# Cross-attention, layer norms and a 4-bit quantized gated feed-forward block

A Trainium2 kernel in raw Bass, and a series of changes to it. Each change is traced through the code, then its result is given.

The kernel cuts 2048 token rows into eight chunks of 256 and runs the feed-forward block of chunk f = c - 1 in slices between the attention steps of chunk c. The Tensor engine does transposes and scores, and runs projections and feed-forward matmuls as three fp16 passes over high and low halves. The Scalar engine writes the high halves, exponentials and Tanh, the Vector engine evicts PSUM and writes the low halves, the Pool engine writes the low half of `hT`, and the Sync engine moves data with DMAs. Every hand-over in the chunk loop is a named semaphore whose count grows through all chunks, so each wait is a formula in the chunk number. For the transposes, `t_at` turns a chunk and a name from the 24 entries of `T_ORDER` into a running ordinal for `tr_done`, `t_hi` and `t_lo`.

## The inputs

The reference program's inputs, by name, type and shape:

~~~text
x: float32 [32, 64, 512]
ctx_4096: float32 [32, 64, 512]
L0_xattn_Wq: float32 [512, 512]
L0_xattn_bq: float32 [512]
L0_xattn_Wk: float32 [512, 512]
L0_xattn_bk: float32 [512]
L0_xattn_Wv: float32 [512, 512]
L0_xattn_bv: float32 [512]
L0_xattn_interference: float32 [16, 4, 4]
L0_xattn_amp: float32 [1]
L0_xattn_Wo: float32 [512, 512]
L0_xattn_bo: float32 [512]
L0_ffn_qweight_gu: uint32 [64, 2752]
L0_ffn_qzeros_gu: uint32 [4, 344]
L0_ffn_scales_gu: float32 [4, 2752]
L0_ffn_g_idx_gu: int32 [512]
L0_ffn_qweight_down: uint32 [172, 512]
L0_ffn_qzeros_down: uint32 [10, 64]
L0_ffn_scales_down: float32 [10, 512]
L0_ffn_g_idx_down: int32 [1376]
~~~

## The kernel

This version passes the check below. Parts that the changes do not touch are left out, as marked.

~~~python
from contextlib import ExitStack
import concourse.bass as bass
from concourse import mybir
P = 128
F32 = mybir.dt.float32
F16 = mybir.dt.float16
I32 = mybir.dt.int32
U32 = mybir.dt.uint32
ALU = mybir.AluOpType
ACT = mybir.ActivationFunctionType
AX_X = mybir.AxisListType.X
ABSMAX = bass.bass_isa.ReduceOp.absmax
BATCH, SEQ, DM = 32, 64, 512
HEADS, SUP, DK = 16, 4, 8
INTER, GROUPS_GU, GROUPS_D = 1376, 4, 10
EPS = 1e-5
KB = DM // P
TOK = 256
TILES = TOK // P
NCHUNK = BATCH * SEQ // TOK
NB = TOK // SEQ
SLOTS = NB * HEADS // 4
FB = (INTER + P - 1) // P
UNITS = (FB + 1) // 2
VROW = 2 * 2 * DK + 1
LN_SCALE = 64.0
P_SCALE = 4096.0
TOP = 14
PASSES = ((0, 0), (0, 1), (1, 0))
OT_STEP = 10
T_ORDER = (["x2T0", "x2T1", "xT0", "xT1"] + [f"pT{s}" for s in range(OT_STEP)] + ["oT0"]
           + [f"pT{s}" for s in range(OT_STEP, SLOTS)] + ["oT1", "cT0", "cT1"])
T_USES = len(T_ORDER)
STEPS = SLOTS + 2
SLICES = 2 * STEPS
def width(block):
    return min(P, INTER - P * block)
def reached(engine, semaphore, value):
    if isinstance(value, int) and value <= 0:
        return
    engine.wait_ge(semaphore, value)
def build(nc, x, ctx_in, Wq, bq, Wk, bk, Wv, bv, interference, amp, Wo, bo,
          qw_gu, qz_gu, sc_gu, gi_gu, qw_d, qz_d, sc_d, gi_d, out):
    with ExitStack() as stack:
        def sb(name, shape, dt):
            return stack.enter_context(nc.sbuf_tensor(name, shape, dt))
        def sem(name):
            return stack.enter_context(nc.semaphore(name))
        WT = sb("WT", [P, 4, 2, KB, DM], F16)
        WGU = sb("WGU", [P, 2, KB, 2 * INTER], F16)
        WD = sb("WD", [P, 2, FB, DM], F16)
# ... lines 52 to 66 left out
        at = [0]
        def carve(nbytes, dt, start=None):
            a = at[0] if start is None else start
            if start is None:
                at[0] += nbytes
            assert a % 4 == 0 and nbytes % 4 == 0 and a + nbytes <= arena_bytes, (a, nbytes)
            v = arena[:, a // 4:(a + nbytes) // 4]
            return v if dt == F32 else v.bitcast(dt)
# ... lines 75 to 108 left out
        wop = [hot_gu, hot_d[:, 0:DM], hot_d[:, DM:2 * DM], carve(2048, F32, so3 + 8192)]
        zint = carve(0 + 2 * INTER * 4, U32, 0)
        dq = [carve(2048, F32, 16384 + 2048 * i) for i in range(4)]
        wint = [carve(2048, U32, 24576 + 2048 * i) for i in range(2)]
        scgu = WD[:, :, :, :].rearrange("p s f n -> p (s f n)").bitcast(F32)[:, 0:2 * INTER]
        zgu = WD[:, :, :, :].rearrange("p s f n -> p (s f n)").bitcast(F32)[:, 2 * INTER:4 * INTER]
        bank = [stack.enter_context(nc.psum_tensor(f"bank{i}", [P, 512], F32)) for i in range(8)]
        SB, TB, JB, GB, UB = bank[0:2], bank[2:4], bank[4:6], bank[6], bank[7]
        MX = small[:, 0:10]
        MR = small[:, 10:20]
        BD = small[:, 20:31]
        PW = small[:, 31:42]
        SC = small[:, 42:53]
        IV = small[:, 53:64]
        KQ, KK, KV, KSM, KWO, KTANH, KH, KY = (small[:, 64 + i:65 + i] for i in range(8))
        T1, T2, T3, T4 = (small[:, 72 + i:73 + i] for i in range(4))
        MASK = small[:, 76:80]
        AMP = small[:, 80:81]
        GID = small[:, 81:82]
        NHALF = small[:, 82:83]
        BQR = small[:, 84:92]
        MXC = small[:, 92:92 + NCHUNK]
        bvx = zd
        S = {n: sem(n) for n in (
            "w_loaded", "wo_permuted", "const_loaded", "ctxm_loaded0", "ctxm_loaded1", "sc_loaded", "qwg_loaded", "qwu_loaded", "qwd_loaded", "gi_loaded",
            "pool_const", "pool_iv", "dve_setup", "t_ready", "fold_done", "fold_evicted", "bias_done", "bias_evicted",
            "max_ready", "max_all", "scale_ready", "whi_done", "wlo_done", "cmax_done",
            "sczu_done", "d_int", "d_sub", "d_w", "d_hi", "d_lo", "prep_done", "zero_done",
            "x_loaded", "ctx_loaded", "k_stacked", "q_stacked", "v_stacked", "y_stored0", "y_stored1",
            "tr_done", "proj_done", "s_done", "pv_done", "wo_done", "g_done", "u_done", "d_done",
            "t_hi", "qk_evicted", "v_hi", "exp_done", "tanh_done", "h_hi",
            "t_lo", "m_hi", "qm_ready", "v_evicted", "v_lo", "max_done", "sub_done", "o_step", "o_ready",
            "x2_part", "x2_ready", "ln_step", "ln_var", "xln_ready", "x2ln_ready", "g_freed", "h_ready", "y_ready",
            "ln_rstd", "h_lo")}
        tile_rows = lambda a: a.rearrange("b s n -> (b s) n").rearrange("(c t p) n -> c p t n", p=P, t=TILES)
        x_d, c_d, y_d = tile_rows(x), tile_rows(ctx_in), tile_rows(out)
        def ap(base, part, nparts, off, dims):
            a = base[part:part + nparts]
            return bass.AP(a.tensor, a.offset + off, [list(a.ap[0])] + [list(d) for d in dims])
        def t_at(c, name):
            if name.startswith("cT") and isinstance(c, int) and c < 0:
                return int(name[2:]) + 1
            if isinstance(c, int) and c == NCHUNK:
                return t_at(c - 1, f"cT{name[-1]}")
            return c * T_USES + T_ORDER.index(name) + 1
        def stack_dmas(e, c, which):
            dst, parts, name, base = ((kstack, (0, 0, 1, 1), "k_stacked", 0) if which == "k" else
                                      (qstack, (0, 1, 0, 1), "q_stacked", 2))
            for G in range(2):
                e.wait_ge(S["qm_ready"], 4 * c + base + G + 1)
                for r, part in enumerate(parts):
                    for a in range(4):
                        e.dma_start(ap(dst, 32 * r, 32, (8 * G + a) * 512, [(4 * 512, 2), (1, 512)]),
                                    ap(masked[:, G], 32 * a, 32, part * 1024, [(512, 2), (1, 512)])
                                    ).then_inc(S[name], 16)
        def v_dmas(e, c):
            for t in range(TILES):
                e.wait_ge(S["v_lo"], 2 * c + t + 1)
                for bb in range(2):
                    for q in range(2):
                        e.dma_start(vv[64 * q:64 * q + 64, 2 * t + bb, q, :, :],
                                    vsb[64 * bb:64 * bb + 64, t, q, :, :]).then_inc(S["v_stacked"], 16)
        def sync_chunk(e, c, first=False, last=False):
            reached(e, S["s_done"], SLOTS * c)
            stack_dmas(e, c, "k")
            reached(e, S["pv_done"], SLOTS * c)
            v_dmas(e, c)
            if not last:
                e.wait_ge(S["tr_done"], t_at(c - 1, "cT1"))
                e.dma_start(cin, c_d[c + 1]).then_inc(S["ctx_loaded"], 16)
            stack_dmas(e, c, "q")
            if not first:
                store(e, c - 1)
            if not last:
                e.wait_ge(S["x2_ready"], 2 * c + 2)
                e.dma_start(xin, x_d[c + 1]).then_inc(S["x_loaded"], 16)
        def store(e, f):
            for t in range(TILES):
                e.wait_ge(S["y_ready"], 2 * f + t + 1)
                e.dma_start(y_d[f, :, t, :], x2[:, t, :]).then_inc(S[f"y_stored{t}"], 16)
        def sync_setup(e):
            for w, a in enumerate((Wq, Wk, Wv, Wo)):
                e.dma_start(wraw[:, w], a.rearrange("(g p) n -> p g n", p=P)).then_inc(S["w_loaded"], 16)
# ... lines 192 to 201 left out
            e.dma_start(bv_row[:, 0:KB], bv.rearrange("(g p) -> p g", p=P), allow_slow_non_contiguous=True).then_inc(S["const_loaded"], 16)
            for c in range(NCHUNK):
                reached(e, S["cmax_done"], c - 1)
                e.dma_start(cmax_st[:, c % 2].rearrange("p (t n) -> p t n", t=TILES), c_d[c]).then_inc(S[f"ctxm_loaded{c % 2}"], 16)
            e.dma_start(scgu[0:GROUPS_GU, :], sc_gu).then_inc(S["sc_loaded"], 16)
            e.dma_start(scd[0:GROUPS_D, :], sc_d).then_inc(S["sc_loaded"], 16)
            def rows(src, dst, s, r0, blocks, nrow, c0, cols, step, name):
                e.dma_start(bass.AP(dst.tensor, dst[s:s + 1].offset, [[dst.ap[0][0] * 8, nrow], [cols, blocks], [1, cols]]),
                            bass.AP(src.tensor, src.offset + r0 * step + c0, [[step, nrow], [16 * step, blocks], [1, cols]])
                            ).then_inc(S[name], 16)
            for half, name in enumerate(("qwg_loaded", "qwu_loaded")):
                for s in range(8):
                    rows(qw_gu, qw_st[half], s, 0, KB, 16, half * INTER, INTER, 2 * INTER, name)
            e.dma_start(zraw[0:GROUPS_GU, 0:2 * INTER // 8], qz_gu).then_inc(S["gi_loaded"], 16)
            e.wait_ge(S["cmax_done"], NCHUNK)
            e.dma_start(gidx[0:GROUPS_GU, 0:DM].bitcast(I32), gi_gu.partition_broadcast(GROUPS_GU)).then_inc(S["gi_loaded"], 16)
            e.wait_ge(S["prep_done"], 1)
            e.dma_start(gidx[0:GROUPS_D, :].bitcast(I32), gi_d.partition_broadcast(GROUPS_D)).then_inc(S["gi_loaded"], 16)
            e.dma_start(zraw[0:GROUPS_D, 0:DM // 8], qz_d).then_inc(S["gi_loaded"], 16)
            e.wait_ge(S["d_int"], 3 * KB)
            whole = FB - 1
            tail_rows = (INTER - whole * P) // 8
            for s in range(8):
                rows(qw_d, qw_st[0], s, 0, whole, 16, 0, DM, DM, "qwd_loaded")
                e.dma_start(bass.AP(qw_st[0].tensor, qw_st[0][s:s + 1].offset + whole * DM, [[qw_st[0].ap[0][0] * 8, tail_rows], [1, DM]]),
                            bass.AP(qw_d.tensor, qw_d.offset + whole * 16 * DM, [[DM, tail_rows], [1, DM]])
                            ).then_inc(S["qwd_loaded"], 16)
        GU_COLS = [(0, 512), (512, 512), (1024, 352)]
        dequant_units = [(kb, half, c0, n) for half in range(2) for kb in range(KB) for c0, n in GU_COLS]
        ND = len(dequant_units)
        def pe_setup(e):
# ... lines 233 to 235 left out
            for w in range(4):
                banks = bank[4 * (w % 2):4 * (w % 2) + 4]
                reached(e, S["fold_evicted"], w - 1)
                for cb in range(KB):
                    for g in range(KB):
                        if w < 3:
                            mm = e.matmul(banks[cb][:, g * P:(g + 1) * P], wraw[:, w, g, cb * P:(cb + 1) * P],
                                          tmat[:, g, :], start=True, stop=True)
                        else:
                            if cb == 0 and g == 0:
                                e.wait_ge(S["wo_permuted"], 1)
                            mm = e.transpose(banks[cb][:, g * P:(g + 1) * P], wop[g][:, cb * P:(cb + 1) * P], ident[:, :])
                mm.then_inc(S["fold_done"], 1)
            e.wait_ge(S["fold_evicted"], 4)
            e.wait_ge(S["const_loaded"], 16 * 21)
            for i in range(2):
                for g in range(KB):
                    mm = e.matmul(bank[0][:, 4 * i + g:4 * i + g + 1], tmat[:, g, :], BQR[:, 4 * i + g:4 * i + g + 1],
                                  start=True, stop=True)
            e.wait_ge(S["t_ready"], 2)
            for g in range(KB):
                mm = e.matmul(bank[1][:, g * P:(g + 1) * P], bvx[:, g * P:(g + 1) * P], tmat[:, g, :],
                              start=True, stop=True)
            mm.then_inc(S["bias_done"], 1)
            e.wait_ge(S["prep_done"], 1)
            for n, (kb, half, c0, cols) in enumerate(dequant_units):
                gather(e, n, hot_gu[0:GROUPS_GU, kb * P:(kb + 1) * P],
                       scgu[0:GROUPS_GU, half * INTER + c0:half * INTER + c0 + cols],
                       zgu[0:GROUPS_GU, half * INTER + c0:half * INTER + c0 + cols], P, cols)
            e.wait_ge(S["prep_done"], 2)
            for fb in range(FB):
                m = width(fb)
                gather(e, ND + fb, hot_d[0:GROUPS_D, fb * P:fb * P + m], scd[0:GROUPS_D, :], zd[0:GROUPS_D, :], m, DM)
        def gather(e, n, hot, scales, zeros, rows, cols):
            reached(e, S["d_w"], n - 1)
            e.matmul(bank[2 + 2 * (n % 2)][0:rows, 0:cols], hot, zeros, start=True, stop=True)
            e.matmul(bank[3 + 2 * (n % 2)][0:rows, 0:cols], hot, scales, start=True, stop=True).then_inc(S["sczu_done"], 1)
        def t_free(e, c, name):
            n = t_at(c, name)
            reached(e, S["t_hi"], n - 2)
            reached(e, S["t_lo"], n - 2)
            return TB[(T_ORDER.index(name)) % 2]
        def pe_transpose_tiles(e, c, kind, src, ready, count):
            for t in range(TILES):
                name = f"{kind}{t}"
                tb = t_free(e, c, name)
                e.wait_ge(ready, count(t))
                for kb in range(KB):
                    mm = e.transpose(tb[:, kb * P:(kb + 1) * P], src[:, t, kb * P:(kb + 1) * P], ident[:, :])
                mm.then_inc(S["tr_done"], 1)
        def pe_project(e, w, G, jb):
            for g2 in range(2):
                g = 2 * G + g2
                n = 0
                for kb in range(KB):
                    for sp, mp in PASSES:
                        mm = e.matmul(jb[:, g2 * TOK:(g2 + 1) * TOK], WT[:, w, sp, kb, g * P:(g + 1) * P],
                                      actT[:, mp, kb, :], start=(n == 0), stop=(n == 11))
                        n += 1
            mm.then_inc(S["proj_done"], 1)
        def pe_rows(e, w, t, jb, done):
            n = 0
            for kb in range(KB):
                for sp, mp in PASSES:
                    mm = e.matmul(jb[:, :], actT[:, sp, kb, t * P:(t + 1) * P], WT[:, w, mp, kb, :],
                                  start=(n == 0), stop=(n == 11))
                    n += 1
            mm.then_inc(done, 1)
        def pe_ffn(e, f):
            for u in range(UNITS):
                blocks = range(2 * u, min(2 * u + 2, FB))
                for half, pb in ((0, GB), (1, UB)):
                    if u >= 1:
                        e.wait_ge(S["g_freed" if half == 0 else "h_ready"], UNITS * f + u)
                    for i, fb in enumerate(blocks):
                        m = width(fb)
                        n = 0
                        for kb in range(KB):
                            for sp, mp in PASSES:
                                mm = e.matmul(pb[0:m, i * TOK:(i + 1) * TOK],
                                              WGU[:, sp, kb, half * INTER + fb * P:half * INTER + fb * P + m],
                                              x2T[:, mp, kb, :], start=(n == 0), stop=(n == 11))
                                if i == len(blocks) - 1 and n == 11:
                                    mm.then_inc(S["g_done" if half == 0 else "u_done"], 1)
                                n += 1
                                yield 1
            for t, pb in ((0, GB), (1, UB)):
                e.wait_ge(S["g_freed" if t == 0 else "h_ready"], UNITS * (f + 1))
                n = 0
                for fb in range(FB):
                    if fb % 2 == 0:
                        e.wait_ge(S["h_lo"], UNITS * f + fb // 2 + 1)
                    m = width(fb)
                    for sp, mp in PASSES:
                        mm = e.matmul(pb[:, :], hT[0:m, sp, fb, t * P:(t + 1) * P], WD[0:m, mp, fb, :],
                                      start=(n == 0), stop=(n == 3 * FB - 1))
                        n += 1
                        if n == 3 * FB:
                            mm.then_inc(S["d_done"], 1)
                        yield 2
        def pe_chunk(e, c, first=False, last=False):
            f = None if first else c - 1
            if first:
                pe_transpose_tiles(e, -1, "cT", cin, S["ctx_loaded"], lambda t: 16)
            e.wait_ge(S["t_lo"], t_at(c - 1, "cT1"))
            reached(e, S["x2_part"], 2 * c - 1)
            pe_project(e, 1, 0, JB[0])
            reached(e, S["x2_part"], 2 * c)
            pe_project(e, 1, 1, JB[1])
            if not first:
# ... lines 346 to 349 left out
            pe_transpose_tiles(e, c, "xT", xln, S["xln_ready"], lambda t: 2 * c + t + 1)
            e.wait_ge(S["t_lo"], t_at(c, "xT1"))
            for G in range(2):
                e.wait_ge(S["v_evicted"], 2 * c + G + 1)
# ... lines 354 to 357 left out
            def ffn_slice():
                due[0] += 1
                while spent[0] < total * due[0] / SLICES:
                    cost = next(ffn, None)
                    if cost is None:
                        break
                    spent[0] += cost
            for step in range(STEPS):
# ... lines 366 to 386 left out
                if step >= 2:
                    s = step - 2
                    b, g = s // 4, s % 4
                    if s == 0:
                        e.wait_ge(S["v_stacked"], 128 * (c + 1))
                    if s < 2:
                        e.wait_ge(S["qk_evicted"], 4 * c + 3 + s)
                    else:
                        reached(e, S["o_ready"], SLOTS * c + s - 1)
                    e.wait_ge(S["t_lo"], t_at(c, f"pT{s}"))
                    for i in range(4):
                        for part in range(2):
# ... lines 399 to 405 left out
            pe_o_transpose(e, c, 1)
            e.wait_ge(S["t_lo"], t_at(c, "oT1"))
            for t in range(TILES):
                reached(e, S["o_ready"], SLOTS * c + SLOTS - 1 + t)
# ... lines 410 to 412 left out
        def pe_o_transpose(e, c, pair):
            tb = t_free(e, c, f"oT{pair}")
            e.wait_ge(S["o_ready"], SLOTS * c + 8 * pair + 8)
            for b2 in range(2):
                for hh in range(2):
                    k = 2 * b2 + hh
                    mm = e.transpose(tb[:, k * P:(k + 1) * P], obuf[:, b2, hh * P:(hh + 1) * P], ident[:, :])
            mm.then_inc(S["tr_done"], 1)
# ... lines 421 to 435 left out
        def act_hi(e, c, name):
            e.wait_ge(S["tr_done"], t_at(c, name))
            src, dst, scale = halves(name)
            if name.startswith("oT"):
                for b2 in range(2):
                    ins = e.activation(dst[b2][0], src[b2], ACT.Copy)
            else:
                ins = e.activation(dst[0], src, ACT.Copy, scale=scale)
            ins.then_inc(S["t_hi"], 1)
        def dve_lo(e, c, name):
            e.wait_ge(S["t_hi"], t_at(c, name))
            src, dst, scale = halves(name)
            if name.startswith("oT"):
                for b2 in range(2):
                    ins = e.scalar_tensor_tensor(dst[b2][1], src[b2], scale, dst[b2][0], ALU.mult, ALU.subtract)
            else:
                ins = e.scalar_tensor_tensor(dst[1], src, scale, dst[0], ALU.mult, ALU.subtract)
            ins.then_inc(S["t_lo"], 1)
        def ffn_slots():
            total = 12 * 2 * FB + 2 * 2 * 3 * FB
            g, u, spent = [], [], 0
            for n in range(UNITS):
                k = 12 * min(2, FB - 2 * n)
                g.append(spent + k)
                u.append(spent + 2 * k)
                spent += 2 * k
            d = [spent + 6 * FB, spent + 12 * FB]
            where = lambda x: -(-x * SLICES // total) - 1
            return [where(v) for v in g], [where(v) for v in u], [where(v) for v in d]
        G_AT, U_AT, D_AT = ffn_slots()
        def act_setup(e):
# ... lines 467 to 473 left out
            e.activation(bqk[:, :, :].rearrange("p a b -> p (a b)"), bank[0][:, 0:8], ACT.Copy).then_inc(S["bias_evicted"], 1)
            e.wait_ge(S["scale_ready"], 1)
            for w in range(4):
                e.activation(WT[:, w, 0], wraw[:, w], ACT.Copy, scale=SC[:, w:w + 1]).then_inc(S["whi_done"], 1)
            for n, (kb, half, c0, cols) in enumerate(dequant_units):
                e.wait_ge(S["d_w"], n + 1)
                e.activation(WGU[:, 0, kb, half * INTER + c0:half * INTER + c0 + cols], dq[n % 4][:, 0:cols],
                             ACT.Copy).then_inc(S["d_hi"], 1)
            for fb in range(FB):
# ... lines 483 to 486 left out
        def act_qk(e, c, i, w, G):
            e.wait_ge(S["proj_done"], 6 * c + i + 1)
            if w == 1:
                if not (isinstance(c, int) and c == 0):
                    e.wait_ge(S["tr_done"], t_at(c - 1, f"pT{SLOTS - 2 + G}"))
            else:
                e.wait_ge(S["v_lo"], 2 * c + G + 1)
            for g2 in range(2):
                g = 2 * G + g2
                ins = e.activation(pring[:, G, g2 * TOK:(g2 + 1) * TOK], JB[G][:, g2 * TOK:(g2 + 1) * TOK], ACT.Identity,
                                   bias=bqk[:, w, g:g + 1], scale=(KQ if w == 0 else KK))
            ins.then_inc(S["qk_evicted"], 1)
        def act_ffn(e, f, slot):
            for u in range(UNITS):
                blocks = min(2, FB - 2 * u)
                m, cols = width(2 * u), blocks * TOK
                if G_AT[u] == slot:
                    e.wait_ge(S["g_done"], UNITS * f + u + 1)
                    if u >= 2:
                        e.wait_ge(S["h_lo"], UNITS * f + u - 1)
                    e.activation(hbuf[0:m, u % 2, 0:cols], GB[0:m, 0:cols], ACT.Tanh,
                                 scale=KTANH[0:m]).then_inc(S["tanh_done"], 1)
                if U_AT[u] + 1 == slot:
                    e.wait_ge(S["h_ready"], UNITS * f + u + 1)
                    e.activation(hT[0:m, 0, 2 * u:2 * u + blocks, :].rearrange("p a t -> p (a t)"),
                                 hbuf[0:m, u % 2, 0:cols], ACT.Copy).then_inc(S["h_hi"], 1)
        def act_chunk(e, c, first=False, last=False):
            f = None if first else c - 1
            if first:
                act_hi(e, -1, "cT0"), act_hi(e, -1, "cT1")
            act_qk(e, c, 0, 1, 0)
            act_qk(e, c, 1, 1, 1)
            if not first:
                act_hi(e, c, "x2T0"), act_hi(e, c, "x2T1")
            for t in range(TILES):
                e.wait_ge(S["v_evicted"], 2 * c + t + 1)
                reached(e, S["v_stacked"], 128 * c)
                e.activation(ap(vsb[:, t], 0, P, 0, [(VROW, HEADS), (HEADS * VROW, 2), (1, 16)]),
                             pring[:, t, :].rearrange("p (h q n) -> p h q n", h=HEADS, q=2), ACT.Copy).then_inc(S["v_hi"], 1)
            act_hi(e, c, "xT0"), act_hi(e, c, "xT1")
            act_qk(e, c, 4, 0, 0)
            act_qk(e, c, 5, 0, 1)
            for step in range(STEPS + 1):
                if not first:
                    act_ffn(e, f, 2 * step - 1)
                if step == OT_STEP + 1:
                    act_hi(e, c, "oT0")
                if 1 <= step <= SLOTS:
                    s = step - 1
                    reached(e, S["pv_done"], SLOTS * c + s - 1)
                    act_hi(e, c, f"pT{s}")
                if not first:
                    act_ffn(e, f, 2 * step)
                if step < SLOTS:
                    e.wait_ge(S["sub_done"], SLOTS * c + step + 1)
                    e.activation(pring[:, step % 2, :], pring[:, step % 2, :], ACT.Exp, scale=KSM).then_inc(S["exp_done"], 1)
            act_hi(e, c, "oT1")
            if not last:
                e.wait_ge(S["wo_done"], 2 * c + 2)
                act_hi(e, c, "cT0"), act_hi(e, c, "cT1")
        n_setup = [0]
        def link(e, ins):
            n_setup[0] += 1
            ins.then_inc(S["dve_setup"], 1)
            e.wait_ge(S["dve_setup"], n_setup[0])
        def dve_setup(e):
# ... lines 553 to 586 left out
            for c in range(NCHUNK):
                e.wait_ge(S[f"ctxm_loaded{c % 2}"], 16 * (c // 2 + 1))
                e.tensor_reduce(MXC[:, c:c + 1], cmax_st[:, c % 2], AX_X, ALU.max,
                                apply_absolute_value=True).then_inc(S["cmax_done"], 1)
            e.wait_ge(S["cmax_done"], NCHUNK)
            e.tensor_reduce(MX[:, 4:5], MXC, AX_X, ALU.max)
            e.wait_ge(S["sc_loaded"], 32)
# ... lines 594 to 600 left out
            e.tensor_reduce(MX[:, 6:7], bqk[:, 1, :], AX_X, ALU.max, apply_absolute_value=True)
            e.tensor_reduce(MX[:, 7:8], bv_row[:, :], AX_X, ALU.max, apply_absolute_value=True).then_inc(S["max_ready"], 1)
            e.wait_ge(S["max_all"], 1)
            link(e, e.tensor_copy(BD[:, 0:5], MR[:, 0:5]))
            link(e, e.tensor_scalar(BD[:, 5:7], MR[:, 8:10], 16.0, None, ALU.mult))
# ... lines 606 to 615 left out
            def product(dst, terms, factor):
                link(e, e.tensor_scalar(dst, terms[0], factor, None, ALU.mult))
                for t in terms[1:]:
                    link(e, e.tensor_scalar(dst, dst, t, None, ALU.mult))
# ... lines 620 to 628 left out
            product(KY, [inv(10), inv(6)], 1.0)
            link(e, e.tensor_scalar(bqk[:, 0, :], bqk[:, 0, :], sc(7), None, ALU.mult))
            link(e, e.tensor_scalar(bqk[:, 1, :], bqk[:, 1, :], sc(8), None, ALU.mult))
            e.tensor_scalar(bv_row[:, :], bv_row[:, :], sc(9), None, ALU.mult).then_inc(S["scale_ready"], 1)
            for w in range(4):
                e.wait_ge(S["whi_done"], w + 1)
                e.scalar_tensor_tensor(WT[:, w, 1], wraw[:, w], sc(w), WT[:, w, 0], ALU.mult, ALU.subtract).then_inc(S["wlo_done"], 1)
            def prepare(groups, rows, cols, hot, zdst, count):
                e.wait_ge(S["gi_loaded"], count)
                link(e, e.tensor_copy(hot[0:groups, 0:rows], gidx[0:groups, 0:rows].bitcast(I32)))
                link(e, e.tensor_scalar(gidx[0:groups, 0:rows], hot[0:groups, 0:rows], 0.0, float(groups), ALU.is_lt, ALU.mult))
                link(e, e.tensor_tensor(hot[0:groups, 0:rows], hot[0:groups, 0:rows], gidx[0:groups, 0:rows], ALU.add))
                link(e, e.tensor_scalar(hot[0:groups, 0:rows], hot[0:groups, 0:rows], 0.0, float(groups - 1), ALU.max, ALU.min))
                link(e, e.tensor_scalar(hot[0:groups, 0:rows], hot[0:groups, 0:rows], GID[0:groups], None, ALU.is_equal))
                e.wait_ge(S["wlo_done"], 4)
                for k in range(8):
                    ins = e.tensor_scalar(ap(zint, 0, groups, k, [(8, cols // 8)]), zraw[0:groups, 0:cols // 8], 4 * k, 15,
                                          ALU.logical_shift_right, ALU.bitwise_and)
                link(e, ins)
                e.tensor_scalar(zdst[0:groups, 0:cols], zint[0:groups, 0:cols], 1.0, None, ALU.add).then_inc(S["prep_done"], 1)
            prepare(GROUPS_GU, DM, 2 * INTER, hot_gu, zgu, 32)
            prepare(GROUPS_D, INTER, DM, hot_d, zd, 64)
            for n, (kb, half, c0, cols) in enumerate(dequant_units):
                if n == 0:
                    e.wait_ge(S["qwg_loaded"], 128)
                if half == 1 and n == ND // 2:
                    e.wait_ge(S["qwu_loaded"], 128)
                src = qw_st[half][:, kb * INTER + c0:kb * INTER + c0 + cols]
                dve_dequant(e, n, src, P, cols, SC[:, 5:6],
                            [WGU[:, i, kb, half * INTER + c0:half * INTER + c0 + cols] for i in range(2)])
            e.wait_ge(S["qwd_loaded"], 256)
            for fb in range(FB):
                m = width(fb)
                dve_dequant(e, ND + fb, qw_st[0][0:m, fb * DM:(fb + 1) * DM], m, DM, SC[0:m, 6:7],
                            [WD[0:m, i, fb, :] for i in range(2)])
        def dve_dequant(e, n, src, rows, cols, scale, dst):
            k = n % 2
            e.tensor_scalar(wint[k][0:rows, 0:cols], src, smalli[0:rows, 1:2].bitcast(U32), 15,
                            ALU.logical_shift_right, ALU.bitwise_and).then_inc(S["d_int"], 1)
            e.wait_ge(S["d_int"], n + 1)
            e.wait_ge(S["sczu_done"], n + 1)
            w = dq[n % 4][0:rows, 0:cols]
            e.tensor_tensor(w, wint[k][0:rows, 0:cols], bank[2 + 2 * k][0:rows, 0:cols], ALU.subtract).then_inc(S["d_sub"], 1)
            e.wait_ge(S["d_sub"], n + 1)
            e.scalar_tensor_tensor(w, w, scale, bank[3 + 2 * k][0:rows, 0:cols], ALU.mult, ALU.mult).then_inc(S["d_w"], 1)
            e.wait_ge(S["d_hi"], n + 1)
            e.tensor_tensor(dst[1], w, dst[0], ALU.subtract).then_inc(S["d_lo"], 1)
        def ln_stats(e, c, k, src):
            e.bn_stats(stats[:, k, :], src).then_inc(S["ln_step"], 1)
            e.wait_ge(S["ln_step"], 8 * c + 2 * k + 1)
            e.memset(T4, 0.0)
            e.bn_aggr(mv[:, k, :], stats[:, k, :]).then_inc(S["ln_step"], 1)
            e.wait_ge(S["ln_step"], 8 * c + 2 * k + 2)
            e.tensor_scalar(vareps[:, k:k + 1], mv[:, k, 1:2], EPS, LN_SCALE ** -2, ALU.add, ALU.mult).then_inc(S["ln_var"], 1)
        def ln_apply(e, c, k, src, done):
            e.wait_ge(S["ln_rstd"], 4 * c + k + 1)
            e.tensor_scalar(xln[:, k % 2, :], src, mv[:, k, 0:1], rstd[:, k:k + 1], ALU.subtract, ALU.mult).then_inc(done, 1)
# ... lines 686 to 701 left out
        def dve_o(e, c, s):
# ... lines 703 to 710 left out
            if s == 8:
                e.wait_ge(S["tr_done"], t_at(c, "oT0"))
            if s == 0:
                reached(e, S["tr_done"], t_at(c - 1, "oT1") if not (isinstance(c, int) and c == 0) else 0)
            e.tensor_tensor(obuf[:, b % 2, 64 * g:64 * g + 64].rearrange("p (n d) -> p n d", n=8), osum[:, k],
                            ap(rinv, 0, P, 8 * k, [(1, 8), (0, 8)]), ALU.mult).then_inc(S["o_ready"], 1)
        def dve_ffn(e, f, slot):
            for u in range(UNITS):
# ... lines 719 to 721 left out
                if G_AT[u] == slot:
                    e.wait_ge(S["tanh_done"], UNITS * f + u + 1)
                    e.scalar_tensor_tensor(hb, hb, 1.0, GB[0:m, 0:cols], ALU.add, ALU.mult).then_inc(S["g_freed"], 1)
                if U_AT[u] == slot:
                    e.wait_ge(S["u_done"], UNITS * f + u + 1)
                    e.wait_ge(S["g_freed"], UNITS * f + u + 1)
                    e.scalar_tensor_tensor(hb, hb, KH[0:m], UB[0:m, 0:cols], ALU.mult, ALU.mult).then_inc(S["h_ready"], 1)
            for t in range(TILES):
                if D_AT[t] == slot:
                    e.wait_ge(S["d_done"], 2 * f + t + 1)
                    e.scalar_tensor_tensor(x2[:, t, :], (GB, UB)[t][:, :], KY, x2[:, t, :], ALU.mult, ALU.add).then_inc(S["y_ready"], 1)
        def dve_chunk(e, c, first=False, last=False):
            f = None if first else c - 1
# ... lines 735 to 743 left out
            for t in range(TILES):
                e.wait_ge(S["proj_done"], 6 * c + 3 + t)
                e.scalar_tensor_tensor(pring[:, t, :], JB[t][:, :], KV, bv_row[:, :], ALU.mult, ALU.add).then_inc(S["v_evicted"], 1)
                e.wait_ge(S["v_hi"], 2 * c + t + 1)
                e.tensor_tensor(ap(vsb[:, t], 0, P, 16, [(VROW, HEADS), (HEADS * VROW, 2), (1, 16)]),
                                pring[:, t, :].rearrange("p (h q n) -> p h q n", h=HEADS, q=2),
                                ap(vsb[:, t], 0, P, 0, [(VROW, HEADS), (HEADS * VROW, 2), (1, 16)]), ALU.subtract).then_inc(S["v_lo"], 1)
            for t in range(TILES):
                if not first:
                    e.wait_ge(S["tr_done"], t_at(c, f"x2T{t}"))
                ln_apply(e, c, t, xin[:, t, :], S["xln_ready"])
            dve_lo(e, c, "xT0"), dve_lo(e, c, "xT1")
            dve_mask(e, c, 2, 0, 0)
            dve_mask(e, c, 3, 0, 1)
            for step in range(STEPS + 1):
# ... lines 759 to 762 left out
                if step < SLOTS:
                    s = step
                    src = SB[s % 2][:, :].rearrange("p (n k) -> p n k", n=8)
                    e.wait_ge(S["s_done"], SLOTS * c + s + 1)
                    e.tensor_reduce(negmax[:, s % 2, :], src, AX_X, ALU.max, negate=True).then_inc(S["max_done"], 1)
                    e.wait_ge(S["max_done"], SLOTS * c + s + 1)
                    if s >= 2:
                        e.wait_ge(S["tr_done"], t_at(c, f"pT{s - 2}"))
                    e.tensor_tensor(pring[:, s % 2, :].rearrange("p (n k) -> p n k", n=8), src,
                                    ap(negmax, 0, P, 8 * (s % 2), [(1, 8), (0, 64)]), ALU.add).then_inc(S["sub_done"], 1)
                if step == OT_STEP + 1:
                    dve_lo(e, c, "oT0")
# ... lines 775 to 779 left out
            for t in range(TILES):
                e.wait_ge(S["wo_done"], 2 * c + t + 1)
                if not first:
                    e.wait_ge(S[f"y_stored{t}"], 16 * (f + 1))
                e.scalar_tensor_tensor(x2[:, t, :], JB[t][:, :], KWO, xin[:, t, :], ALU.mult, ALU.add).then_inc(S["x2_part"], 1)
                e.wait_ge(S["x2_part"], 2 * c + t + 1)
                e.tensor_tensor(x2[:, t, :], x2[:, t, :], bo_row[:, :], ALU.add).then_inc(S["x2_ready"], 1)
                e.wait_ge(S["x2_ready"], 2 * c + t + 1)
                ln_stats(e, c, 2 + t, x2[:, t, :])
# ... lines 789 to 792 left out
        def pool_setup(e):
# ... lines 794 to 805 left out
            e.affine_select(out=v, in_=v, compare_op=ALU.is_ge, fill=0.0, base=3, pattern=[[32, 4], [0, 4], [4, 8]],
                            channel_multiplier=-1).then_inc(S["pool_const"], 1)
            e.wait_ge(S["max_ready"], 1)
            e.partition_all_reduce(MR, MX, P, ABSMAX).then_inc(S["max_all"], 1)
        def pool_ln(e, c, ks):
            for k in ks:
                e.wait_ge(S["ln_var"], 4 * c + k + 1)
                e.tensor_tensor(rstd[:, k:k + 1], vareps[:, k:k + 1], NHALF, ALU.pow).then_inc(S["ln_rstd"], 1)
        def pool_ffn(e, f):
            for u in range(UNITS):
                blocks = min(2, FB - 2 * u)
                m, cols = width(2 * u), blocks * TOK
                flat = lambda i: hT[0:m, i, 2 * u:2 * u + blocks, :].rearrange("p a t -> p (a t)")
                e.wait_ge(S["h_hi"], UNITS * f + u + 1)
                e.tensor_tensor(flat(1), hbuf[0:m, u % 2, 0:cols], flat(0), ALU.subtract).then_inc(S["h_lo"], 1)
        block = stack.enter_context(nc.Block())
        ready = ["setup_pe", "setup_act", "setup_dve", "setup_pool"]
        R = {n: sem(n) for n in ready}
        @block.sync
        def _(sp):
# ... lines 826 to 835 left out
            for t in range(TILES):
                sp.wait_ge(S[f"y_stored{t}"], 16 * NCHUNK)
        @block.tensor
        def _(pe):
# ... lines 840 to 847 left out
            pe_transpose_tiles(pe, NCHUNK, "x2T", xln, S["x2ln_ready"], lambda t: 2 * (NCHUNK - 1) + t + 1)
            pe.wait_ge(S["t_lo"], t_at(NCHUNK, "x2T1"))
            for _ in pe_ffn(pe, NCHUNK - 1):
                pass
        @block.scalar
        def _(act):
            act_setup(act)
            act.activation(small[:, 83:84], small[:, 82:83], ACT.Copy).then_inc(R["setup_act"], 1)
            act.wait_ge(R["setup_pe"], 1)
            act.wait_ge(R["setup_dve"], 1)
            act_chunk(act, 0, first=True)
            with act.Fori(1, NCHUNK - 1) as c:
                act_chunk(act, c)
            act_chunk(act, NCHUNK - 1, last=True)
            act_hi(act, NCHUNK, "x2T0"), act_hi(act, NCHUNK, "x2T1")
            for slot in range(SLICES + 1):
                act_ffn(act, NCHUNK - 1, slot)
# ... lines 865 to 880 left out
        def _(pool):
            pool_setup(pool)
            pool.wait_ge(R["setup_dve"], 1)
            pool_ln(pool, 0, (0, 1, 2, 3))
            with pool.Fori(1, NCHUNK) as c:
                pool_ln(pool, c, (0, 1))
                pool_ffn(pool, c - 1)
                pool_ln(pool, c, (2, 3))
            pool_ffn(pool, NCHUNK - 1)
_INS = ["x", "ctx_4096", "L0_xattn_Wq", "L0_xattn_bq", "L0_xattn_Wk", "L0_xattn_bk", "L0_xattn_Wv", "L0_xattn_bv",
# ... lines 891 to 893 left out
def kernel(**inputs):
# ... lines 895 to 899 left out
    for name in _INS:
        a = np.ascontiguousarray(inputs[name])
        arrays[f"in_{name}"] = a
        args.append(nc.dram_tensor(f"in_{name}", a.shape, mybir.dt.from_np(a.dtype), kind="ExternalInput").ap())
    out = nc.dram_tensor("out_y", (BATCH, SEQ, DM), F32, kind="ExternalOutput").ap()
# ... lines 905 to 908 left out
~~~

## The check

Each version is built for the chip and then run in the instruction-level simulator with its race detector on. The run must end, and the outputs must be finite and agree with the reference within bounds. A version can fail by a data race (a PSUM bank conflict among them), a semaphore race, a deadlock, NaN or inf, wrong values, a read of memory that it has not written, or a refusal by the build. The simulator fills memory that was never written with NaN and refuses most reads of bytes that still belong to an earlier tile.

## Change 1, to the kernel above

~~~diff
--- before.py
+++ after.py
@@ -502,12 +502,13 @@
                 m, cols = width(2 * u), blocks * TOK
                 if G_AT[u] == slot:
                     e.wait_ge(S["g_done"], UNITS * f + u + 1)
-                    if u >= 2:
-                        e.wait_ge(S["h_lo"], UNITS * f + u - 1)
+                    reached(e, S["h_lo"], UNITS * f + max(u - 1, 0))
                     e.activation(hbuf[0:m, u % 2, 0:cols], GB[0:m, 0:cols], ACT.Tanh,
                                  scale=KTANH[0:m]).then_inc(S["tanh_done"], 1)
                 if U_AT[u] + 1 == slot:
                     e.wait_ge(S["h_ready"], UNITS * f + u + 1)
+                    if u == 0:
+                        reached(e, S["d_done"], 2 * f)
                     e.activation(hT[0:m, 0, 2 * u:2 * u + blocks, :].rearrange("p a t -> p (a t)"),
                                  hbuf[0:m, u % 2, 0:cols], ACT.Copy).then_inc(S["h_hi"], 1)
         def act_chunk(e, c, first=False, last=False):
~~~

`act_ffn` now waits on `h_lo` before every Tanh write of `hbuf`, counting from earlier chunks, and waits on `d_done` before the first copy into `hT`. Two things are to be checked: whether `UNITS * f + max(u - 1, 0)` on `h_lo` covers the last reader of each `hbuf` half, and whether `d_done` reaches `2 * f` without depending on the waiting copy.

`pool_ffn` reads `hbuf[0:m, u % 2, 0:cols]` and posts `h_lo` once per unit, six times a chunk because `UNITS` is 6. The Tanh of unit u overwrites the half last used by unit u - 2. For u >= 2 the units 0 to u - 2 of this chunk bring the count to 6f + u - 1, which is the threshold. For u = 0 and u = 1 the last users are units 4 and 5 of the chunk before, at counts 6f - 1 and 6f, and the threshold is 6f. The copy into `hT`, and the Vector steps whose `h_ready` it waits for, finish before each `h_lo`, because the Pool subtraction waits on `h_hi`. Both halves are covered.

The down matmuls post `d_done` at `n == 3 * FB`, once for each of two tiles, so chunks 0 to f - 1 give 2f. In chunk f - 1 they wait for `g_freed` or `h_ready` at 6f and for `h_lo` at most 6(f - 1) + 6 = 6f. All of these belong to chunk f - 1, whose copies stand earlier in the Scalar stream. The waiting copy feeds none of them, so the wait is always met.

Verdict: it passes the check.

Result: the version passed the check.

## Change 2, on top of change 1

~~~diff
--- before.py
+++ after.py
@@ -305,8 +305,12 @@
             for u in range(UNITS):
                 blocks = range(2 * u, min(2 * u + 2, FB))
                 for half, pb in ((0, GB), (1, UB)):
-                    if u >= 1:
-                        e.wait_ge(S["g_freed" if half == 0 else "h_ready"], UNITS * f + u)
+                    if half == 0:
+                        reached(e, S["g_freed"], UNITS * f + u)
+                        if u == 0:
+                            reached(e, S["y_ready"], 2 * f)
+                    else:
+                        reached(e, S["h_ready"], UNITS * f + u)
                     for i, fb in enumerate(blocks):
                         m = width(fb)
                         n = 0
@@ -320,7 +324,7 @@
                                 n += 1
                                 yield 1
             for t, pb in ((0, GB), (1, UB)):
-                e.wait_ge(S["g_freed" if t == 0 else "h_ready"], UNITS * (f + 1))
+                reached(e, S["g_freed" if t == 0 else "h_ready"], UNITS * f + UNITS)
                 n = 0
                 for fb in range(FB):
                     if fb % 2 == 0:
@@ -507,8 +511,6 @@
                                  scale=KTANH[0:m]).then_inc(S["tanh_done"], 1)
                 if U_AT[u] + 1 == slot:
                     e.wait_ge(S["h_ready"], UNITS * f + u + 1)
-                    if u == 0:
-                        reached(e, S["d_done"], 2 * f)
                     e.activation(hT[0:m, 0, 2 * u:2 * u + blocks, :].rearrange("p a t -> p (a t)"),
                                  hbuf[0:m, u % 2, 0:cols], ACT.Copy).then_inc(S["h_hi"], 1)
         def act_chunk(e, c, first=False, last=False):
@@ -521,7 +523,7 @@
                 act_hi(e, c, "x2T0"), act_hi(e, c, "x2T1")
             for t in range(TILES):
                 e.wait_ge(S["v_evicted"], 2 * c + t + 1)
-                reached(e, S["v_stacked"], 128 * c)
+                reached(e, S["v_stacked"], 64 * c)
                 e.activation(ap(vsb[:, t], 0, P, 0, [(VROW, HEADS), (HEADS * VROW, 2), (1, 16)]),
                              pring[:, t, :].rearrange("p (h q n) -> p h q n", h=HEADS, q=2), ACT.Copy).then_inc(S["v_hi"], 1)
             act_hi(e, c, "xT0"), act_hi(e, c, "xT1")
~~~

`pe_ffn` waits on `g_freed`, `h_ready` and `y_ready` from the first unit, `act_ffn` loses its `d_done` wait, and the `v_stacked` threshold becomes `64 * c`. Two things are to be checked: whether the remaining waits order the previous chunk's `hT` reads before the new `hT` writes, and whether all earlier `v_dmas` reads of `vsb` finish before `act_chunk` rewrites it.

The down matmuls of chunk f - 1 read `hT`, and the last one of each tile posts `d_done`, reaching 2f. The Vector eviction of tile 1 waits for `d_done` at 2(f - 1) + 2 = 2f and posts `y_ready` 2f. The Tensor engine now waits for that value before gate unit 0 of chunk f, so the up matmul behind it posts `u_done` 6f + 1 later still. The Vector engine waits for that `u_done` before posting `h_ready` 6f + 1, and the copy into `hT` waits for that `h_ready`. The removed wait was implied by this chain, and nothing in it depends on chunk f's own copies.

`v_dmas` issues 2 x 2 x 2 = 8 transfers of 16, so a chunk adds 128 to `v_stacked` and `64 * c` alone covers half. In chunk c - 1, however, the Tensor engine executes `e.wait_ge(S["v_stacked"], 128 * (c + 1))` with its own chunk number, which is 128c. Its projections for chunk c follow. `act_qk(e, c, 0, 1, 0)` waits for `proj_done` 6c + 1 before the `vsb` writes, so all earlier reads are complete.

Verdict: it passes the check.

Result: the version passed the check.

## Change 3, on top of change 2

~~~diff
--- before.py
+++ after.py
@@ -148,8 +148,6 @@
         def t_at(c, name):
             if name.startswith("cT") and isinstance(c, int) and c < 0:
                 return int(name[2:]) + 1
-            if isinstance(c, int) and c == NCHUNK:
-                return t_at(c - 1, f"cT{name[-1]}")
             return c * T_USES + T_ORDER.index(name) + 1
         def stack_dmas(e, c, which):
             dst, parts, name, base = ((kstack, (0, 0, 1, 1), "k_stacked", 0) if which == "k" else
@@ -511,6 +509,8 @@
                                  scale=KTANH[0:m]).then_inc(S["tanh_done"], 1)
                 if U_AT[u] + 1 == slot:
                     e.wait_ge(S["h_ready"], UNITS * f + u + 1)
+                    if u == 0:
+                        reached(e, S["d_done"], 2 * f)
                     e.activation(hT[0:m, 0, 2 * u:2 * u + blocks, :].rearrange("p a t -> p (a t)"),
                                  hbuf[0:m, u % 2, 0:cols], ACT.Copy).then_inc(S["h_hi"], 1)
         def act_chunk(e, c, first=False, last=False):
@@ -523,7 +523,7 @@
                 act_hi(e, c, "x2T0"), act_hi(e, c, "x2T1")
             for t in range(TILES):
                 e.wait_ge(S["v_evicted"], 2 * c + t + 1)
-                reached(e, S["v_stacked"], 64 * c)
+                reached(e, S["v_stacked"], 128 * c)
                 e.activation(ap(vsb[:, t], 0, P, 0, [(VROW, HEADS), (HEADS * VROW, 2), (1, 16)]),
                              pring[:, t, :].rearrange("p (h q n) -> p h q n", h=HEADS, q=2), ACT.Copy).then_inc(S["v_hi"], 1)
             act_hi(e, c, "xT0"), act_hi(e, c, "xT1")
~~~

The `NCHUNK` case leaves `t_at`, the `d_done` wait returns to `act_ffn`, and the `v_stacked` threshold returns to `128 * c`. Two things are to be checked: whether `tr_done`, `t_hi` and `t_lo` reach the values `t_at(NCHUNK, ...)` gives for the closing `x2T` transposes, and whether `d_done` reaches `2 * f` without depending on the copy into `hT` that waits for it.

`T_ORDER` has 24 names, so `t_at(NCHUNK, "x2T0")` is now 8 * 24 + 1 = 193. `act_hi` posts `t_hi` once per name: 24 times in each of chunks 0 to 6, where chunk 0 has the two opening `cT` tiles in place of `x2T`. Chunk 7 is `last` and skips `cT0` and `cT1`, which gives 22. The total before the closing tiles is 7 * 24 + 22 = 190.

For the closing `x2T0`, `t_free` waits for `t_hi` at 193 - 2 = 191. The Tensor engine stops at 190, before the transposes. `t_hi` 191 must come from `act_hi(act, NCHUNK, "x2T0")`, which first waits for `tr_done` 193. `tr_done` too stands at 190 after chunk 7, and the two closing transposes, which sit behind the `t_hi` wait, would bring it only to 192, so 193 is out of reach. The circle is closed.

`d_done` itself is sound: chunk f - 1's two down groups wait on that chunk's six units, so 2f is reached without the waiting copy. The closing feed-forward pass never starts, because both engines wait on each other first.

Verdict: it deadlocks.

Result: the version deadlocked.

~~~text
DeadlockException: Deadlock detected!
simulate(): machine quiescent with 16 timeline(s) still parked — deadlock:
  core 0 I-3180: parked on SemWait { wait: SyncWait { sync_type: semaphore, id: 147, ant_name: Some("t_hi"), wait_mode: sem_ge_imm, wait_value: Some(191), wait_reg: None }, receive_overhead_ns: 12 }
  core 0 I-4203: parked on SemWait { wait: SyncWait { sync_type: semaphore, id: 139, ant_name: Some("tr_done"), wait_mode: sem_ge_imm, wait_value: Some(193), wait_reg: None }, receive_overhead_ns: 8 }
  core 0 I-4205: parked on DeviceAcquire { device: Engine { engine: Activation, component: WAIT_STAGE }, role: OTHER, parts: DeviceParts { mask: 65535, mode: 0 } }
  core 0 I-4207: parked on DeviceAcquire { device: Engine { engine: Activation, component: WAIT_STAGE }, role: OTHER, parts: DeviceParts { mask: 65535, mode: 0 } }
[cut]
~~~

## Change 4, on top of change 2

~~~diff
--- before.py
+++ after.py
@@ -132,7 +132,7 @@
         S = {n: sem(n) for n in (
             "w_loaded", "wo_permuted", "const_loaded", "ctxm_loaded0", "ctxm_loaded1", "sc_loaded", "qwg_loaded", "qwu_loaded", "qwd_loaded", "gi_loaded",
             "pool_const", "pool_iv", "dve_setup", "t_ready", "fold_done", "fold_evicted", "bias_done", "bias_evicted",
-            "max_ready", "max_all", "scale_ready", "whi_done", "wlo_done", "cmax_done",
+            "max_ready", "max_all", "scale_ready", "whi_done", "wlo_done", "cmax_done", "gather_ready",
             "sczu_done", "d_int", "d_sub", "d_w", "d_hi", "d_lo", "prep_done", "zero_done",
             "x_loaded", "ctx_loaded", "k_stacked", "q_stacked", "v_stacked", "y_stored0", "y_stored1",
             "tr_done", "proj_done", "s_done", "pv_done", "wo_done", "g_done", "u_done", "d_done",
@@ -148,8 +148,6 @@
         def t_at(c, name):
             if name.startswith("cT") and isinstance(c, int) and c < 0:
                 return int(name[2:]) + 1
-            if isinstance(c, int) and c == NCHUNK:
-                return t_at(c - 1, f"cT{name[-1]}")
             return c * T_USES + T_ORDER.index(name) + 1
         def stack_dmas(e, c, which):
             dst, parts, name, base = ((kstack, (0, 0, 1, 1), "k_stacked", 0) if which == "k" else
@@ -215,7 +213,7 @@
             e.dma_start(zraw[0:GROUPS_GU, 0:2 * INTER // 8], qz_gu).then_inc(S["gi_loaded"], 16)
             e.wait_ge(S["cmax_done"], NCHUNK)
             e.dma_start(gidx[0:GROUPS_GU, 0:DM].bitcast(I32), gi_gu.partition_broadcast(GROUPS_GU)).then_inc(S["gi_loaded"], 16)
-            e.wait_ge(S["prep_done"], 1)
+            e.wait_ge(S["prep_done"], 2)
             e.dma_start(gidx[0:GROUPS_D, :].bitcast(I32), gi_d.partition_broadcast(GROUPS_D)).then_inc(S["gi_loaded"], 16)
             e.dma_start(zraw[0:GROUPS_D, 0:DM // 8], qz_d).then_inc(S["gi_loaded"], 16)
             e.wait_ge(S["d_int"], 3 * KB)
@@ -257,12 +255,12 @@
                 mm = e.matmul(bank[1][:, g * P:(g + 1) * P], bvx[:, g * P:(g + 1) * P], tmat[:, g, :],
                               start=True, stop=True)
             mm.then_inc(S["bias_done"], 1)
-            e.wait_ge(S["prep_done"], 1)
+            e.wait_ge(S["gather_ready"], 1)
             for n, (kb, half, c0, cols) in enumerate(dequant_units):
                 gather(e, n, hot_gu[0:GROUPS_GU, kb * P:(kb + 1) * P],
                        scgu[0:GROUPS_GU, half * INTER + c0:half * INTER + c0 + cols],
                        zgu[0:GROUPS_GU, half * INTER + c0:half * INTER + c0 + cols], P, cols)
-            e.wait_ge(S["prep_done"], 2)
+            e.wait_ge(S["gather_ready"], 2)
             for fb in range(FB):
                 m = width(fb)
                 gather(e, ND + fb, hot_d[0:GROUPS_D, fb * P:fb * P + m], scd[0:GROUPS_D, :], zd[0:GROUPS_D, :], m, DM)
@@ -511,6 +509,8 @@
                                  scale=KTANH[0:m]).then_inc(S["tanh_done"], 1)
                 if U_AT[u] + 1 == slot:
                     e.wait_ge(S["h_ready"], UNITS * f + u + 1)
+                    if u == 0:
+                        reached(e, S["d_done"], 2 * f)
                     e.activation(hT[0:m, 0, 2 * u:2 * u + blocks, :].rearrange("p a t -> p (a t)"),
                                  hbuf[0:m, u % 2, 0:cols], ACT.Copy).then_inc(S["h_hi"], 1)
         def act_chunk(e, c, first=False, last=False):
@@ -523,7 +523,7 @@
                 act_hi(e, c, "x2T0"), act_hi(e, c, "x2T1")
             for t in range(TILES):
                 e.wait_ge(S["v_evicted"], 2 * c + t + 1)
-                reached(e, S["v_stacked"], 64 * c)
+                reached(e, S["v_stacked"], 128 * c)
                 e.activation(ap(vsb[:, t], 0, P, 0, [(VROW, HEADS), (HEADS * VROW, 2), (1, 16)]),
                              pring[:, t, :].rearrange("p (h q n) -> p h q n", h=HEADS, q=2), ACT.Copy).then_inc(S["v_hi"], 1)
             act_hi(e, c, "xT0"), act_hi(e, c, "xT1")
@@ -648,9 +648,12 @@
                     ins = e.tensor_scalar(ap(zint, 0, groups, k, [(8, cols // 8)]), zraw[0:groups, 0:cols // 8], 4 * k, 15,
                                           ALU.logical_shift_right, ALU.bitwise_and)
                 link(e, ins)
-                e.tensor_scalar(zdst[0:groups, 0:cols], zint[0:groups, 0:cols], 1.0, None, ALU.add).then_inc(S["prep_done"], 1)
+                link(e, e.tensor_scalar(zdst[0:groups, 0:cols], zint[0:groups, 0:cols], 1.0, None, ALU.add))
             prepare(GROUPS_GU, DM, 2 * INTER, hot_gu, zgu, 32)
+            e.memset(T3, 0.0).then_inc(S["prep_done"], 2)
+            e.memset(T3, 0.0).then_inc(S["gather_ready"], 1)
             prepare(GROUPS_D, INTER, DM, hot_d, zd, 64)
+            e.memset(T3, 0.0).then_inc(S["gather_ready"], 1)
             for n, (kb, half, c0, cols) in enumerate(dequant_units):
                 if n == 0:
                     e.wait_ge(S["qwg_loaded"], 128)
~~~

The gathers wait on a new `gather_ready`, `prep_done` rises by two at once, `t_at` loses its `NCHUNK` case, and the `d_done` and `128 * c` waits return. Two things are to be checked: whether each `prep_done` and `gather_ready` value follows completion of the `prepare` work it guards, and whether `tr_done`, `t_hi` and `t_lo` reach the values of `t_at(NCHUNK, ...)`.

`link` posts `dve_setup` and waits for `n_setup[0]`, and `prepare` now ends in a linked `zdst` write. The memset raising `prep_done` by 2 therefore follows the first `prepare`, and `gather_ready` 2 follows the second, so the guarded work is complete at each value. The carriers are adjacent: `e.memset(T3, 0.0).then_inc(S["prep_done"], 2)` and `e.memset(T3, 0.0).then_inc(S["gather_ready"], 1)`. Both write `small[:, 74:75]`, and no wait separates them. The Trainium skill, "VectorE: DVE Perf Modes", calls the flush after an operation a start gap and no visibility fence. The second write is unordered against the first: a data race. Both store 0.0, so either order leaves the same value, but the checker's rule is broken.

`t_at(NCHUNK, "x2T0")` is now 193, so `t_free` wants `t_hi` 191. `act_hi` posts 24 in each of seven chunks and 22 in the last, 190 in all, and its next post waits for `tr_done` 193, which even the two closing transposes behind that `t_hi` wait would not reach. That second fault lies after all eight chunks, while the memsets are in setup, so the race is met first.

Verdict: it fails with a data race.

Result: the version failed with a data race.

~~~text
RaceCondition: Single-core race (core 0)
WRITE(small) without proper synchronization with prior op WRITE(small) which is DVE instruction #112, but this WRITE is only synchronized with DVE instructions through #111.
Prior Instruction I-4431 : DVE Memset out=[dt.float32@small_set+74:[[104, 128], [1, 1]]] mode=Const constant=0  update:S[prep_done]+=2
Current Instruction I-4432 : DVE Memset out=[dt.float32@small_set+74:[[104, 128], [1, 1]]] mode=Const constant=0  update:S[gather_ready]++1
~~~

## Change 5, on top of change 2

~~~diff
--- before.py
+++ after.py
@@ -511,6 +511,8 @@
                                  scale=KTANH[0:m]).then_inc(S["tanh_done"], 1)
                 if U_AT[u] + 1 == slot:
                     e.wait_ge(S["h_ready"], UNITS * f + u + 1)
+                    if u == 0:
+                        reached(e, S["d_done"], 2 * f)
                     e.activation(hT[0:m, 0, 2 * u:2 * u + blocks, :].rearrange("p a t -> p (a t)"),
                                  hbuf[0:m, u % 2, 0:cols], ACT.Copy).then_inc(S["h_hi"], 1)
         def act_chunk(e, c, first=False, last=False):
@@ -523,7 +525,7 @@
                 act_hi(e, c, "x2T0"), act_hi(e, c, "x2T1")
             for t in range(TILES):
                 e.wait_ge(S["v_evicted"], 2 * c + t + 1)
-                reached(e, S["v_stacked"], 64 * c)
+                reached(e, S["v_stacked"], 128 * c)
                 e.activation(ap(vsb[:, t], 0, P, 0, [(VROW, HEADS), (HEADS * VROW, 2), (1, 16)]),
                              pring[:, t, :].rearrange("p (h q n) -> p h q n", h=HEADS, q=2), ACT.Copy).then_inc(S["v_hi"], 1)
             act_hi(e, c, "xT0"), act_hi(e, c, "xT1")
~~~

`act_ffn` again waits on `d_done` before the first `hT` copy of a chunk, and the `v_stacked` threshold in `act_chunk` returns to `128 * c`. Two things are to be checked: whether `d_done` reaches `2 * f` without depending on the copy that waits for it, and whether `v_stacked` reaches `128 * c` from DMAs issued before that chunk's `vsb` writes.

`pe_ffn` posts `d_done` at `n == 3 * FB`, once for each of two tiles, so the chunks before f bring it to 2f. Those down matmuls wait for `g_freed` or `h_ready` at `UNITS * f + UNITS` of their own chunk and for its `h_lo` up to six units, all products of chunk f - 1. Gate unit 0 of chunk f also waits for `y_ready` 2f, whose eviction waited for `d_done` 2f. By the time the copy has seen `h_ready` 6f + 1, `d_done` stands at 2f. The copy feeds nothing it waits for.

`v_dmas` starts eight DMAs a chunk, each adding 16, so chunks 0 to c - 1 give 128c. The Trainium skill, "DMA: Bandwidth & Descriptors", says only a transfer's full 16 means all its data landed, and 128c is the full sum. Those DMAs wait for `v_lo` at most 2(c - 1) + 2 = 2c, posted by chunk c - 1's Vector writes. The Tensor engine also waits for 128c within chunk c - 1, before its chunk c projections, so the threshold is met without any chunk c write of `vsb`.

Verdict: it passes the check.

Result: the version passed the check.
